# A change to a kernel

A Trainium2 kernel in raw Bass. Each change is traced through the code before it is run; then its result is given, and at the end why.

## The inputs

The reference program's inputs, by name, type and shape:

~~~text
x: float32 [128, 128, 256]
ctx_1024: float32 [128, 128, 256]
mask_1x1xSxS2_ik0: int32 [1, 1, 128, 128]
g_xattn: float32 [1]
g_ffn: float32 [1]
L0_xattn_Wv: float32 [256, 256]
L0_xattn_bv: float32 [256]
L0_xattn_Wk: float32 [256, 256]
L0_xattn_bk: float32 [256]
L0_xattn_Wq: float32 [256, 256]
L0_xattn_bq: float32 [256]
L0_xattn_Wo: float32 [256, 256]
L0_xattn_bo: float32 [256]
L0_ffn_weight: float32 [256, 256]
L0_ffn_aux_weight1: float32 [256, 256]
L0_ffn_aux_weight2: float32 [256, 256]
L0_ffn_bias: float32 [256]
~~~

## The kernel

This version passes the check below. Parts that the changes do not touch are left out, as marked.

~~~python
from contextlib import ExitStack
import concourse.bass as bass
from concourse import mybir
F32 = mybir.dt.float32
F32R = mybir.dt.float32r
I32 = mybir.dt.int32
ACT = mybir.ActivationFunctionType
ALU = mybir.AluOpType
AX = mybir.AxisListType
P = 128
E = 256
KT = E // P
H = 16
D = E // H
HT = P // D
G = 4
GROUPS = H // G
PAIR = 2
TOK = PAIR * P
UNITS = PAIR * GROUPS
SLOT = 2 * D
EPS = 1e-5
FAR = 2.0 ** 100
def gated_xattn_block(nc, x, ctx, mask, g_xattn, g_ffn, Wv, bv, Wk, bk, Wq, bq, Wo, bo,
                      W1, W2, W3, b_ffn, out):
    N = x.shape[0]
    NP = N // PAIR
    BODY = 4
# ... lines 29 to 31 left out
    with ExitStack() as stack:
        def sb(name, shape, dt=F32):
            return stack.enter_context(nc.sbuf_tensor(name, shape, dt))
        def psum(name, shape):
            return stack.enter_context(nc.psum_tensor(name, shape, F32))
        def sem(name):
            return stack.enter_context(nc.semaphore(name))
# ... lines 39 to 41 left out
        wq_raw, wk_raw, wv_raw = (sb(n, [P, KT, E]) for n in ("wq_raw", "wk_raw", "wv_raw"))
        wq_s, wk_s, wv_s, wo_s, wf_s = (sb(n, [P, 2, KT, E], F32R) for n in ("wq_s", "wk_s", "wv_s", "wo_s", "wf_s"))
        wo_raw, w1_s, w2_s, w3_s = (sb(n, [P, KT, E]) for n in ("wo_raw", "w1_s", "w2_s", "w3_s"))
        wo_g = sb("wo_g", [P, KT, E])
        wq_neg = sb("wq_neg", [P, KT, E])
        bq_neg = sb("bq_neg", [P, KT])
        wT_s = sb("wT_s", [P, KT, E])
        w23_s = sb("w23_s", [P, KT, E])
        w123_s = sb("w123_s", [P, KT, E])
        bq_s, bk_s, bv_s = (sb(n, [P, KT]) for n in ("bq_s", "bk_s", "bv_s"))
        bo_raw = sb("bo_raw", [1, E])
        bv_wide = sb("bv_wide", [P, KT, P])
        bo_g = sb("bo_g", [P, E])
        bf_raw = sb("bf_raw", [1, E])
        bf_low = sb("bf_low", [1, E], F32R)
        bf_rows = sb("bf_rows", [P, E], F32R)
# ... lines 58 to 60 left out
        ones_row = sb("ones_row", [1, P])
# ... lines 62 to 64 left out
        ctx_in = [sb(f"ctx_in{i}", [P, PAIR, E]) for i in range(2)]
        xn = sb("xn", [P, PAIR, E])
        xT = sb("xT", [P, 2, KT, TOK], F32R)
        cT = sb("cT", [P, 2, KT, TOK], F32R)
        qT = [sb(f"qT{i}", [P, 2, KT, TOK], F32R) for i in range(2)]
        kT = sb("kT", [P, 2, KT, TOK], F32R)
        k_blocks = [sb(f"k_blocks{i}", [P, 2 * KT, HT, TOK], F32R) for i in range(2)]
        v_gap = [sb(f"v_gap{i}", [P, PAIR, H // 2, 3, D]) for i in range(2)]
        y = [sb(f"y{i}", [P, PAIR, E]) for i in range(2)]
        yn = sb("yn", [P, PAIR, E])
        yT = sb("yT", [P, 2, KT, TOK], F32R)
        th = sb("th", [P, PAIR, E])
        res = [sb(f"res{i}", [P, PAIR, E]) for i in range(2)]
        stat6 = sb("stat6", [P, 2, PAIR, 6])
        stat2 = sb("stat2", [P, 2, PAIR, 2])
# ... lines 80 to 88 left out
        ps_s = [psum(f"ps_s{i}", [P, G, P]) for i in range(2)]
        ps_attT = [psum(f"ps_attT{i}", [P, G, P]) for i in range(2)]
        ps_a = psum("ps_a", [P, KT, TOK])
        ps_m = [psum(f"ps_m{i}", [P, 512]) for i in range(3)]
        STEPS = ("xT", "yT", "v", "o", "q", "cT", "f", "k")
        BANK = {name: i % len(ps_m) for i, name in enumerate(STEPS)}
        first_landed = sem("first_landed")
        later_landed = sem("later_landed")
        consts_ready = sem("consts_ready")
        setup_pe = sem("setup_pe")
        setup_act = sem("setup_act")
        setup_dve = sem("setup_dve")
        x_landed = [sem(f"x_landed{i}") for i in range(BODY)]
        ctx_landed = [sem(f"ctx_landed{i}") for i in range(2)]
        blocks_landed = [sem(f"blocks_landed{i}") for i in range(2)]
        out_stored = [sem(f"out_stored{i}") for i in range(2)]
        (stat1_ready, xn_ready, xT_done, xT_high, xT_ready, cT_done, cT_high, cT_ready, k_done,
         k_high, k_ready, q_done, q_high, q_ready, v_done, v_ready, s_done, negs_ready, probs_ready,
# ... lines 107 to 114 left out
             "th_ready", "res_ready", "dve_step", "pool_step", "ln_constants", "x_biased", "bias_landed"))
        CONSTS = 7
        FIRST, LATER = 16 * 9, 16 * 6
        (SETUP_HIGH, SETUP_LOW, SETUP_Q, W2_T, W23, W1_T, W123, OUT_BIAS, LATER_HIGH, BF_LOW, LATER_LOW) = range(1, 12)
        block = stack.enter_context(nc.Block())
        class Pair:
            def __init__(self, quot, rem):
                self.quot, self.rem = quot + rem // BODY if rem // BODY else quot, rem % BODY
                self.n = self.quot * BODY + self.rem if self.rem else self.quot * BODY
                self.known = isinstance(self.n, int)
            def times(self, per, plus):
                return self.quot * (BODY * per) + (self.rem * per + plus)
            def lap(self, ring, per):
                return self.quot * (BODY // ring * per) + (self.rem // ring + 1) * per
            def back(self, k):
                return Pair(self.quot, self.rem - k)
            def exists(self):
                return not self.known or 0 <= self.n < NP
        def turns(eng, body):
            for t in range(BODY):
                body(Pair(0, t))
            with eng.Fori(1, NP // BODY - 1) as i:
                for r in range(BODY):
                    body(Pair(i, r))
            for t in range(NP - BODY, NP + 3):
                body(Pair(t // BODY, t % BODY))
        def wait(eng, semaphore, value):
            if not isinstance(value, int) or value > 0:
                eng.wait_ge(semaphore, value)
        def unit(b, u):
            return b.back(-(u // UNITS)), u % UNITS
        BY_ACT = (2, 3, 7)
        BY_DVE = tuple(u for u in range(UNITS) if u not in BY_ACT)
        def copied(b, u):
            for semaphore, units in ((attT_by_act, BY_ACT), (attT_by_dve, BY_DVE)):
                if u in units:
                    return semaphore, b.times(len(units), units.index(u) + 1)
        @block.sync
        def _(sp):
            def load_weight(dst, src, landed):
                sp.dma_start(dst[:], src.rearrange("(k p) n -> p k n", p=P)).then_inc(landed, 16)
            def load_column(dst, src, landed):
                sp.dma_start(dst[:], src.rearrange("(k p) -> p k", p=P), allow_slow_non_contiguous=True).then_inc(landed, 16)
            def load_first():
                for dst, src in ((wk_raw, Wk), (wv_raw, Wv), (wq_raw, Wq)):
                    load_weight(dst, src, first_landed)
                for dst, src in ((bk_s, bk), (bq_s, bq), (bv_s, bv)):
                    load_column(dst, src, first_landed)
                for j, src in enumerate((g_xattn, g_ffn)):
                    sp.dma_start(gates[:, j:j + 1], src.rearrange("(a n) -> a n", a=1).to_broadcast([P, 1])).then_inc(first_landed, 16)
                sp.dma_start(mask_i[:], mask[0, 0]).then_inc(first_landed, 16)
            def load_later():
                for dst, src in ((w2_s, W2), (w3_s, W3), (w1_s, W1), (wo_raw, Wo)):
                    load_weight(dst, src, later_landed)
                for dst, src in ((bo_raw, bo), (bf_raw, b_ffn)):
                    sp.dma_start(dst[:], src.rearrange("(a n) -> a n", a=1)).then_inc(later_landed, 16)
            def early(value, most):
                return value if isinstance(value, int) else sp.snap(value, min_val=0, max_val=most)
            def load_x(p):
                n = early(p.n, NP - 1)
                wait(sp, y_ready, p.times(1, -3))
                sp.dma_start(x_in[p.rem][:], x_v[:, bass.ds(n, 1)].rearrange("s p b e -> s (p b) e")).then_inc(x_landed[p.rem], 16)
            def load_ctx(p):
                n = early(p.n, NP - 1)
                wait(sp, cT_done, p.times(1, -1))
                sp.dma_start(ctx_in[p.rem % 2][:], ctx_v[:, bass.ds(n, 1)].rearrange("s p b e -> s (p b) e")).then_inc(ctx_landed[p.rem % 2], 16)
            def spread(p):
                sp.wait_ge(k_ready, p.times(1, 1))
                for h in range(HT):
                    rows = slice(h * D, (h + 1) * D)
                    sp.dma_start(k_blocks[p.rem % 2][rows, :, h, :].bitcast(F32),
                                 kT[rows, :, :, :].rearrange("d a m n -> d (a m) n").bitcast(F32)).then_inc(blocks_landed[p.rem % 2], 16)
            def store(p):
                n, written = early(p.n, NP - 1), early(p.times(1, 1), NP)
                sp.wait_ge(res_ready, written)
                sp.dma_start(out_v[:, bass.ds(n, 1)].rearrange("s p b e -> s (p b) e"), res[p.rem % 2][:]).then_inc(out_stored[p.rem % 2], 16)
            def body(t):
                if t.known and t.n == 0:
                    load_ctx(t)
                    load_x(t)
                    load_first()
                    load_ctx(t.back(-1))
                    load_x(t.back(-1))
                    load_later()
                    sp.wait_ge(consts_ready, CONSTS)
                    spread(t)
                if t.known and t.n == 1:
                    sp.wait_ge(setup_dve, BF_LOW)
                    sp.dma_start(bf_rows[1:2, :].bitcast(F32), bf_low[:].bitcast(F32)).then_inc(bias_landed, 16)
                if t.back(-2).exists():
                    load_ctx(t.back(-2))
                if t.back(-2).exists():
                    load_x(t.back(-2))
                if t.back(3).exists():
                    store(t.back(3))
                if t.back(-1).exists():
                    spread(t.back(-1))
            turns(sp, body)
            for o in out_stored:
                sp.wait_ge(o, 16 * (NP // 2))
        @block.gpsimd
        def _(pool):
# ... lines 217 to 241 left out
            def normalise(which, dst, src, ready, i):
                j = which * PAIR + i
                nc.gpsimd.tensor_scalar(dst[:, i, :], src[:, i, :], ln_t[:, 1, j:j + 1], ln_t[:, 4, j:j + 1],
                                        ALU.mult, ALU.add).then_inc(ready, 1)
            RSTD = 9
# ... lines 247 to 285 left out
            turns(pool, body)
        @block.tensor
        def _(pe):
            read_by = {"xT": (xT_ready, 0), "v": (v_ready, 0), "q": (q_ready, 0), "o": (y_ready, 2), "f": (th_ready, 3),
                       "cT": (cT_ready, -1), "yT": (yT_ready, 3), "k": (k_ready, -1)}
            def bank_of(name, t):
                k, turn, bank = STEPS.index(name), t, BANK[name]
                while True:
                    k -= 1
                    if k < 0:
                        k, turn = len(STEPS) - 1, turn.back(1)
                    if turn.known and turn.n < -1:
                        return ps_m[bank]
                    semaphore, lag = read_by[STEPS[k]]
                    if BANK[STEPS[k]] == bank and turn.back(lag).exists():
                        pe.wait_ge(semaphore, turn.back(lag).times(1, 1))
                        return ps_m[bank]
# ... lines 303 to 307 left out
            PARTS = ((0, 0), (0, 1), (1, 0))
            def project_T(dst, w, src):
                for m in range(KT):
                    terms = [(k, a, b) for k in range(KT) for a, b in PARTS]
                    for n, (k, a, b) in enumerate(terms):
                        last = nc.tensor.matmul(dst[:, m * TOK:(m + 1) * TOK], w[:, a, k, m * P:(m + 1) * P], src[:, b, k, :],
                                                start=(n == 0), stop=(n == len(terms) - 1))
                return last
            def project(dst, src, w, bias=None):
                for i in range(PAIR):
                    o = dst[:, i * E:(i + 1) * E]
                    if bias is not None:
                        nc.tensor.matmul(o, ones_sq[:], bias[:], start=True, stop=False)
                    terms = [(k, a, b) for k in range(KT) for a, b in PARTS]
                    for n, (k, a, b) in enumerate(terms):
                        last = nc.tensor.matmul(o, src[:, a, k, i * P:(i + 1) * P], w[:, b, k, :],
                                                start=(n == 0 and bias is None), stop=(n == len(terms) - 1))
                return last
            def setup(stage):
# ... lines 327 to 350 left out
                if stage == 4:
                    o = ps_a[:, 0, :]
                    nc.tensor.matmul(o, ones_row[:], bo_raw[:], start=True, stop=False)
                    for k in range(KT):
                        last = nc.tensor.matmul(o, bv_wide[:, k, :], wo_raw[:, k, :], start=False, stop=(k == KT - 1))
                    last.then_inc(setup_pe, 1)
            def scores(b, u):
                n, m, odd = u // GROUPS, u % GROUPS // 2, u % 2
                if u == 0:
                    pe.wait_ge(q_ready, b.times(1, 1))
                    pe.wait_ge(blocks_landed[b.rem % 2], b.lap(2, 16 * HT))
                wait(pe, negs_ready, b.times(UNITS, u - 1))
                for i, (a, c) in enumerate(PARTS):
                    last = nc.tensor.matmul(ps_s[u % 2][:], qT[b.rem % 2][:, a, m, n * P:(n + 1) * P],
                                            k_blocks[b.rem % 2][:, c * KT + m, odd:HT:2, n * P:(n + 1) * P],
                                            start=(i == 0), stop=(i == len(PARTS) - 1))
                last.then_inc(s_done, 1)
            def transpose_weights(b, u):
                pe.wait_ge(att_ready, b.times(UNITS, u + 1))
                before = unit(b, u - 2)
                if before[0].exists():
                    pe.wait_ge(*copied(*before))
                for j in range(G):
                    last = nc.tensor.transpose(ps_attT[u % 2][:, j, :], att[u % 2][:, j, :], ident[:])
                last.then_inc(attT_done, 1)
# ... lines 376 to 386 left out
            def body(t):
                nxt, b, c, d = t.back(-1), t.back(1), t.back(2), t.back(3)
                def ahead(u):
                    pair, unit_ahead = unit(b, u + 3)
                    if pair.exists():
                        scores(pair, unit_ahead)
                def attend(u):
                    pair, unit_before = unit(b, u - 1)
                    if pair.exists():
                        weigh_values(pair, unit_before)
                    if b.exists():
                        transpose_weights(b, u)
                    if t.known and t.n == 0:
                        setup(u)
                def step(name, pair, ready, count, work, done):
                    if pair.exists():
                        dst = bank_of(name, t)
                        pe.wait_ge(ready, count)
                        work(dst).then_inc(done, 1)
                def pair_of(src):
                    return lambda dst: transposes(dst, [src[:, i, :] for i in range(PAIR)])
                if t.known and t.n == 0:
                    pe.wait_ge(consts_ready, 3)
                    pe.wait_ge(ctx_landed[0], 16)
                    pair_of(ctx_in[0])(ps_m[BANK["cT"]]).then_inc(cT_done, 1)
                    pe.wait_ge(cT_ready, 1)
                    pe.wait_ge(setup_dve, SETUP_Q)
                    project_T(ps_m[BANK["k"]], wk_s, cT).then_inc(k_done, 1)
                ahead(0)
                step("xT", t, xn_ready, t.times(PAIR, PAIR), pair_of(xn), xT_done)
                attend(0)
                ahead(1)
                step("yT", d, yn_ready, d.times(PAIR, PAIR), pair_of(yn), yT_done)
                step("v", t, cT_ready, t.times(1, 1), lambda dst: project(dst, cT, wv_s), v_done)
                attend(1)
                ahead(2)
                if t.known and t.n == 2:
                    pe.wait_ge(setup_dve, LATER_LOW)
                    pe.wait_ge(bias_landed, 16)
                step("o", c, aT_ready, c.times(1, 1), lambda dst: project(dst, aT, wo_s), o_done)
                attend(2)
                ahead(3)
                step("q", t, xT_ready, t.times(1, 1), lambda dst: project_T(dst, wq_s, xT), q_done)
                attend(3)
                ahead(4)
                step("cT", nxt, ctx_landed[nxt.rem % 2], nxt.lap(2, 16), pair_of(ctx_in[nxt.rem % 2]), cT_done)
                attend(4)
                ahead(5)
                step("f", d, yT_ready, d.times(1, 1), lambda dst: project(dst, yT, wf_s, bf_rows), f_done)
                attend(5)
                ahead(6)
                step("k", nxt, cT_ready, nxt.times(1, 1), lambda dst: project_T(dst, wk_s, cT), k_done)
                attend(6)
                ahead(7)
                attend(7)
            turns(pe, body)
        @block.scalar
        def _(act):
            act.wait_ge(first_landed, FIRST)
            nc.scalar.activation(tgates[:], gates[:], ACT.Tanh).then_inc(setup_act, 1)
            def flat(a):
                return a[:].rearrange("p a b -> p (a b)")
            def high(dst, src, done, count, free, freed, ready, bias=None):
                act.wait_ge(done, count)
                wait(act, free, freed)
                src = src[:] if len(src.shape) == 2 else flat(src)
                if bias is None:
                    last = nc.scalar.activation(dst[:, 0].rearrange("p k n -> p (k n)"), src, ACT.Copy)
                else:
                    for m in range(KT):
                        last = nc.scalar.activation(dst[:, 0, m, :], src[:, m * TOK:(m + 1) * TOK], ACT.Identity, bias=bias[:, m:m + 1])
                last.then_inc(ready, 1)
            def expo(b, u):
                act.wait_ge(negs_ready, b.times(UNITS, u + 1))
                wait(act, att_ready, b.times(UNITS, u - 3))
                for j in range(G):
                    last = nc.scalar.activation(probs[u % 4][:, j, :], negs[u % 2][:, j, :], ACT.Exp, scale=-1.0,
                                                bias=neg_max[u % 2][:, j:j + 1], accum_out=den[u % 4][:, j:j + 1])
                last.then_inc(probs_ready, 1)
            def copy_weights(b, u):
                act.wait_ge(attT_done, b.times(UNITS, u + 1))
                wait(act, pv_done, b.times(UNITS, u - 1))
                nc.scalar.activation(flat(attT[u % 2]), flat(ps_attT[u % 2]), ACT.Copy).then_inc(attT_by_act, 1)
            def high_of_ctx(p):
                high(cT, ps_m[BANK["cT"]], cT_done, p.times(1, 1), v_done, p.times(1, 0), cT_high)
            def high_of_k(p):
                wait(act, s_done, p.times(UNITS, -UNITS))
                if not p.known or p.n > 0:
                    act.wait_ge(blocks_landed[(p.rem - 1) % 2], p.back(1).lap(2, 16 * HT))
                high(kT, ps_m[BANK["k"]], k_done, p.times(1, 1), cT_ready, p.times(1, 0), k_high, bk_s)
            def body(t):
                nxt, b, c, d = t.back(-1), t.back(1), t.back(2), t.back(3)
                if t.known and t.n == 0:
                    high_of_ctx(t)
                    high_of_k(t)
                for u in range(UNITS):
                    if u == 1 and c.exists():
                        high(aT, ps_a, pv_done, c.times(UNITS, UNITS), o_done, c.times(1, 0), aT_high)
                    if unit(b, u - 1)[0].exists() and (u - 1) % UNITS in BY_ACT:
                        copy_weights(*unit(b, u - 1))
                    if unit(b, u + 2)[0].exists():
                        expo(*unit(b, u + 2))
                    if u == 0 and t.exists():
                        high(xT, ps_m[BANK["xT"]], xT_done, t.times(1, 1), q_done, t.times(1, 0), xT_high)
                    if u == 1 and d.exists():
                        high(yT, ps_m[BANK["yT"]], yT_done, d.times(1, 1), f_done, d.times(1, 0), yT_high)
                    if u == 1 and t.exists():
                        act.wait_ge(v_done, t.times(1, 1))
                        wait(act, pv_done, t.times(UNITS, -UNITS))
                        nc.scalar.activation(v_gap[t.rem % 2][:, :, :, 0:3:2, :].rearrange("p b a z d -> p (b a) z d"),
                                             ps_m[BANK["v"]][:].rearrange("p (a z d) -> p a z d", z=2, d=D), ACT.Copy).then_inc(v_ready, 1)
                    if u == 3 and t.exists():
                        high(qT[t.rem % 2], ps_m[BANK["q"]], q_done, t.times(1, 1), xT_ready, t.times(1, 0), q_high, bq_neg)
                    if u == 4 and nxt.exists():
                        high_of_ctx(nxt)
                    if u == 5 and d.exists():
                        act.wait_ge(f_done, d.times(1, 1))
                        wait(act, res_ready, d.times(1, 0))
                        nc.scalar.activation(flat(th), ps_m[BANK["f"]][:], ACT.Tanh).then_inc(th_ready, 1)
                    if u == 6 and nxt.exists():
                        high_of_k(nxt)
            turns(act, body)
        @block.vector
        def _(dve):
            def flat(a):
                return a.rearrange("p k n -> p (k n)")
            def setup_first():
                nc.vector.memset(stat2[:].rearrange("p a b c -> p (a b c)"), 1.0)
                dve.wait_ge(first_landed, FIRST)
                nc.vector.tensor_scalar(wq_neg[:], wq_raw[:], -float(D) ** -0.5, None, ALU.mult)
                nc.vector.tensor_scalar(bq_neg[:], bq_s[:], -float(D) ** -0.5, None, ALU.mult)
                nc.vector.tensor_copy(bv_wide[:], bv_s[:].unsqueeze(2).to_broadcast([P, KT, P]))
                for dst, src in ((wk_s, wk_raw), (wv_s, wv_raw)):
                    last = nc.vector.tensor_copy(flat(dst[:, 0]), flat(src[:]))
                last.then_inc(setup_dve, 1)
                dve.wait_ge(setup_dve, SETUP_HIGH)
                nc.vector.tensor_copy(flat(wq_s[:, 0]), flat(wq_neg[:]))
                for dst, src in ((wk_s, wk_raw), (wv_s, wv_raw)):
                    last = nc.vector.tensor_tensor(flat(dst[:, 1]), flat(src[:]), flat(dst[:, 0]), ALU.subtract)
                last.then_inc(setup_dve, 1)
                dve.wait_ge(setup_dve, SETUP_LOW)
                nc.vector.tensor_scalar(far[:], mask_i[:], 0, FAR, ALU.is_equal, ALU.mult)
                nc.vector.tensor_tensor(flat(wq_s[:, 1]), flat(wq_neg[:]), flat(wq_s[:, 0]), ALU.subtract).then_inc(setup_dve, 1)
            def setup_products(stage):
                if stage < 4:
                    dst, src = ((wT_s, ps_attT[0]), (w23_s, ps_attT[1]), (wT_s, ps_attT[0]), (w123_s, ps_attT[1]))[stage]
                    dve.wait_ge(setup_pe, stage + 1)
                    nc.vector.tensor_copy(flat(dst[:]), flat(src[:])).then_inc(setup_dve, 1)
                if stage == 4:
                    dve.wait_ge(setup_act, 1)
                    dve.wait_ge(setup_pe, 5)
                    nc.vector.tensor_scalar(flat(wo_g[:]), flat(wo_raw[:]), tgates[:, 0:1], None, ALU.mult)
                    nc.vector.tensor_scalar(bo_g[:], ps_a[:, 0, :], tgates[:, 0:1], None, ALU.mult).then_inc(setup_dve, 1)
            def setup_later(stage):
                weights = ((wo_s, wo_g), (wf_s, w123_s))
                if stage == 0:
                    dve.wait_ge(setup_dve, OUT_BIAS)
                    nc.vector.tensor_copy(bf_rows[0:1, :], bf_raw[:])
                    for dst, src in weights:
                        last = nc.vector.tensor_copy(flat(dst[:, 0]), flat(src[:]))
                    last.then_inc(setup_dve, 1)
                if stage == 1:
                    dve.wait_ge(setup_dve, LATER_HIGH)
                    nc.vector.tensor_tensor(bf_low[:], bf_raw[:], bf_rows[0:1, :], ALU.subtract).then_inc(setup_dve, 1)
                    for dst, src in weights:
                        last = nc.vector.tensor_tensor(flat(dst[:, 1]), flat(src[:]), flat(dst[:, 0]), ALU.subtract)
                    last.then_inc(setup_dve, 1)
# ... lines 554 to 558 left out
            def copy_weights(b, u):
                dve.wait_ge(attT_done, b.times(UNITS, u + 1))
                wait(dve, pv_done, b.times(UNITS, u - 1))
                nc.vector.tensor_copy(flat(attT[u % 2][:]), flat(ps_attT[u % 2][:])).then_inc(attT_by_dve, 1)
            def low(dst, src, high_ready, count, ready, bias=None):
                dve.wait_ge(high_ready, count)
                src = src[:] if len(src.shape) == 2 else flat(src[:])
                if bias is None:
                    last = nc.vector.tensor_tensor(flat(dst[:, 1]), src, flat(dst[:, 0]), ALU.subtract)
                else:
                    for m in range(KT):
                        last = nc.vector.scalar_tensor_tensor(dst[:, 1, m, :], src[:, m * TOK:(m + 1) * TOK], bias[:, m:m + 1],
                                                              dst[:, 0, m, :], ALU.add, ALU.subtract)
                last.then_inc(ready, 1)
            def low_of_ctx(p):
                low(cT, ps_m[BANK["cT"]], cT_high, p.times(1, 1), cT_ready)
            def low_of_k(p):
                low(kT, ps_m[BANK["k"]], k_high, p.times(1, 1), k_ready, bk_s)
            def stats(which, src):
                for i in range(PAIR):
                    last = nc.vector.bn_stats(stat6[:, which, i, :], src[:, i, :])
                last.then_inc(dve_step, 1)
            def moments(which, ready):
                for i in range(PAIR):
                    last = nc.vector.bn_aggr(stat2[:, which, i, :], stat6[:, which, i, :])
                last.then_inc(ready, 1)
            def stats_of_x(p):
                dve.wait_ge(x_landed[p.rem], p.lap(BODY, 16))
                wait(dve, xn_ready, p.times(PAIR, 0))
                stats(0, x_in[p.rem])
            def body(t):
                nxt, b, c, d = t.back(-1), t.back(1), t.back(2), t.back(3)
                taken = min(t.n + (t.n > 0), NP) + max(0, t.n - 2) if t.known else t.times(2, -1)
                if t.known and t.n == 0:
                    setup_first()
                    stats_of_x(t)
                    taken = 1
                    dve.wait_ge(dve_step, taken)
                    moments(0, stat1_ready)
                    low_of_ctx(t)
                    low_of_k(t)
                for u in range(UNITS):
                    x_taken, y_taken = u == 1 and nxt.exists(), u == 4 and c.exists()
                    if x_taken or y_taken:
                        taken = taken + 1
                        dve.wait_ge(dve_step, taken)
                    coming = unit(b, u + 2)
                    if coming[0].exists():
                        dve.wait_ge(s_done, coming[0].times(UNITS, coming[1] + 1))
                    if b.exists():
                        dve.wait_ge(probs_ready, b.times(UNITS, u + 1))
                        nc.vector.reciprocal(den_r[u % 4][:], den[u % 4][:]).then_inc(den_ready, 1)
                    if coming[0].exists():
# ... lines 612 to 617 left out
                        moments(0, stat1_ready)
                    if y_taken:
                        moments(1, stat2_ready)
                    if u == 0 and nxt.exists():
                        stats_of_x(nxt)
                    if u == 1 and t.exists():
                        low(xT, ps_m[BANK["xT"]], xT_high, t.times(1, 1), xT_ready)
                    if u == 2 and d.exists():
                        low(yT, ps_m[BANK["yT"]], yT_high, d.times(1, 1), yT_ready)
                    if u == 3 and c.exists():
                        dve.wait_ge(x_biased, c.times(1, 1))
                        dve.wait_ge(o_done, c.times(1, 1))
                        nc.vector.tensor_tensor(flat(y[c.rem % 2][:]), ps_m[BANK["o"]][:], flat(x_in[c.rem][:]),
                                                ALU.add).then_inc(y_ready, 1)
                        wait(dve, yn_ready, c.times(PAIR, 0))
                        dve.wait_ge(y_ready, c.times(1, 1))
                        stats(1, y[c.rem % 2])
                    if u == 4 and t.exists():
                        low(qT[t.rem % 2], ps_m[BANK["q"]], q_high, t.times(1, 1), q_ready, bq_neg)
                    if u == 5 and nxt.exists():
                        low_of_ctx(nxt)
                    if u == 6 and d.exists():
                        dve.wait_ge(th_ready, d.times(1, 1))
                        wait(dve, out_stored[d.rem % 2], d.lap(2, 16) - 16)
                        nc.vector.scalar_tensor_tensor(flat(res[d.rem % 2][:]), flat(th[:]), tgates[:, 1:2], flat(y[d.rem % 2][:]),
                                                       ALU.mult, ALU.add).then_inc(res_ready, 1)
                    if u == 7 and nxt.exists():
                        low_of_k(nxt)
                    if t.known and t.n == 0:
                        setup_products(u)
                    if t.known and t.n == 1 and u in (3, 4):
                        setup_later(u - 3)
            turns(dve, body)
_INS = ["x", "ctx_1024", "mask_1x1xSxS2_ik0", "g_xattn", "g_ffn", "L0_xattn_Wv", "L0_xattn_bv", "L0_xattn_Wk",
        "L0_xattn_bk", "L0_xattn_Wq", "L0_xattn_bq", "L0_xattn_Wo", "L0_xattn_bo", "L0_ffn_weight",
        "L0_ffn_aux_weight1", "L0_ffn_aux_weight2", "L0_ffn_bias"]
def kernel(**inputs):
# ... lines 655 to 659 left out
    for name in _INS:
        a = np.ascontiguousarray(inputs[name])
        arrays[f"in_{name}"] = a
        args.append(nc.dram_tensor(f"in_{name}", a.shape, mybir.dt.from_np(a.dtype), kind="ExternalInput").ap())
    shape = np.shape(inputs["x"])
    args.append(nc.dram_tensor("out_0", shape, F32, kind="ExternalOutput").ap())
# ... lines 666 to 669 left out
~~~

## The check

Each version is built for the chip and then run in the instruction-level simulator with its race detector on. The run must end, and the outputs must be finite and agree with the reference within bounds. A version can fail by a data race, a semaphore race, a deadlock, NaN or inf, wrong values, a read of memory that it has not written, or a refusal by the build. The simulator fills memory that was never written with NaN and refuses most reads of bytes that still belong to an earlier tile.

## Change 1, to the kernel above

~~~diff
--- before.py
+++ after.py
@@ -14,6 +14,7 @@
 D = E // H
 HT = P // D
 G = 4
+HALF = P // 2
 GROUPS = H // G
 PAIR = 2
 TOK = PAIR * P
@@ -43,12 +44,13 @@
         wq_s, wk_s, wv_s, wo_s, wf_s = (sb(n, [P, 2, KT, E], F32R) for n in ("wq_s", "wk_s", "wv_s", "wo_s", "wf_s"))
         wo_raw, w1_s, w2_s, w3_s = (sb(n, [P, KT, E]) for n in ("wo_raw", "w1_s", "w2_s", "w3_s"))
         wo_g = sb("wo_g", [P, KT, E])
-        wq_neg = sb("wq_neg", [P, KT, E])
-        bq_neg = sb("bq_neg", [P, KT])
+        wq_neg, wk_sorted = sb("wq_neg", [P, KT, E]), sb("wk_sorted", [P, KT, E])
+        bqk_raw, bqk_sorted = sb("bqk_raw", [1, 2, E]), sb("bqk_sorted", [1, 2, E])
+        bqk = sb("bqk", [P, 2, KT])
         wT_s = sb("wT_s", [P, KT, E])
         w23_s = sb("w23_s", [P, KT, E])
         w123_s = sb("w123_s", [P, KT, E])
-        bq_s, bk_s, bv_s = (sb(n, [P, KT]) for n in ("bq_s", "bk_s", "bv_s"))
+        bv_s = sb("bv_s", [P, KT])
         bo_raw = sb("bo_raw", [1, E])
         bv_wide = sb("bv_wide", [P, KT, P])
         bo_g = sb("bo_g", [P, E])
@@ -66,8 +68,9 @@
         xn = sb("xn", [P, PAIR, E])
         xT = sb("xT", [P, 2, KT, TOK], F32R)
         cT = sb("cT", [P, 2, KT, TOK], F32R)
-        qT = [sb(f"qT{i}", [P, 2, KT, TOK], F32R) for i in range(2)]
+        qT = sb("qT", [P, 2, KT, TOK], F32R)
         kT = sb("kT", [P, 2, KT, TOK], F32R)
+        q_parts = [sb(f"q_parts{i}", [P, 2, KT, TOK], F32R) for i in range(2)]
         k_blocks = [sb(f"k_blocks{i}", [P, 2 * KT, HT, TOK], F32R) for i in range(2)]
         v_gap = [sb(f"v_gap{i}", [P, PAIR, H // 2, 3, D]) for i in range(2)]
         y = [sb(f"y{i}", [P, PAIR, E]) for i in range(2)]
@@ -90,7 +93,7 @@
         ps_attT = [psum(f"ps_attT{i}", [P, G, P]) for i in range(2)]
         ps_a = psum("ps_a", [P, KT, TOK])
         ps_m = [psum(f"ps_m{i}", [P, 512]) for i in range(3)]
-        STEPS = ("xT", "yT", "v", "o", "q", "cT", "f", "k")
+        STEPS = ("v", "cT", "q", "o", "k", "yT", "f", "xT")
         BANK = {name: i % len(ps_m) for i, name in enumerate(STEPS)}
         first_landed = sem("first_landed")
         later_landed = sem("later_landed")
@@ -100,6 +103,7 @@
         setup_dve = sem("setup_dve")
         x_landed = [sem(f"x_landed{i}") for i in range(BODY)]
         ctx_landed = [sem(f"ctx_landed{i}") for i in range(2)]
+        q_landed = [sem(f"q_landed{i}") for i in range(2)]
         blocks_landed = [sem(f"blocks_landed{i}") for i in range(2)]
         out_stored = [sem(f"out_stored{i}") for i in range(2)]
         (stat1_ready, xn_ready, xT_done, xT_high, xT_ready, cT_done, cT_high, cT_ready, k_done,
@@ -115,7 +119,8 @@
              "th_ready", "res_ready", "dve_step", "pool_step", "ln_constants", "x_biased", "bias_landed"))
         CONSTS = 7
         FIRST, LATER = 16 * 9, 16 * 6
-        (SETUP_HIGH, SETUP_LOW, SETUP_Q, W2_T, W23, W1_T, W123, OUT_BIAS, LATER_HIGH, BF_LOW, LATER_LOW) = range(1, 12)
+        (SORTED, SETUP_HIGH, SETUP_LOW, SETUP_Q, BIAS_QK, W2_T, W23, W1_T, W123, OUT_BIAS, LATER_HIGH, BF_LOW,
+         LATER_LOW) = range(1, 14)
         block = stack.enter_context(nc.Block())
         class Pair:
             def __init__(self, quot, rem):
@@ -153,13 +158,12 @@
         def _(sp):
             def load_weight(dst, src, landed):
                 sp.dma_start(dst[:], src.rearrange("(k p) n -> p k n", p=P)).then_inc(landed, 16)
-            def load_column(dst, src, landed):
-                sp.dma_start(dst[:], src.rearrange("(k p) -> p k", p=P), allow_slow_non_contiguous=True).then_inc(landed, 16)
             def load_first():
                 for dst, src in ((wk_raw, Wk), (wv_raw, Wv), (wq_raw, Wq)):
                     load_weight(dst, src, first_landed)
-                for dst, src in ((bk_s, bk), (bq_s, bq), (bv_s, bv)):
-                    load_column(dst, src, first_landed)
+                for i, src in enumerate((bq, bk)):
+                    sp.dma_start(bqk_raw[:, i, :], src.rearrange("(a n) -> a n", a=1)).then_inc(first_landed, 16)
+                sp.dma_start(bv_s[:], bv.rearrange("(k p) -> p k", p=P), allow_slow_non_contiguous=True).then_inc(first_landed, 16)
                 for j, src in enumerate((g_xattn, g_ffn)):
                     sp.dma_start(gates[:, j:j + 1], src.rearrange("(a n) -> a n", a=1).to_broadcast([P, 1])).then_inc(first_landed, 16)
                 sp.dma_start(mask_i[:], mask[0, 0]).then_inc(first_landed, 16)
@@ -184,6 +188,17 @@
                     rows = slice(h * D, (h + 1) * D)
                     sp.dma_start(k_blocks[p.rem % 2][rows, :, h, :].bitcast(F32),
                                  kT[rows, :, :, :].rearrange("d a m n -> d (a m) n").bitcast(F32)).then_inc(blocks_landed[p.rem % 2], 16)
+                for h in range(HT):
+                    rows, other = slice(h * D, (h + 1) * D), (h + HT // 2) % HT * D
+                    sp.dma_start(k_blocks[p.rem % 2][other:other + D, 0:KT, h, :].bitcast(F32),
+                                 kT[rows, 0, :, :].bitcast(F32)).then_inc(blocks_landed[p.rem % 2], 16)
+            def spread_q(p):
+                sp.wait_ge(q_ready, p.times(1, 1))
+                for odd in range(2):
+                    own, other = slice(odd * HALF, (odd + 1) * HALF), slice((1 - odd) * HALF, (2 - odd) * HALF)
+                    for part, rows in ((0, own), (1, other)):
+                        sp.dma_start(q_parts[p.rem % 2][rows, odd, :, :].bitcast(F32),
+                                     qT[own, part, :, :].bitcast(F32)).then_inc(q_landed[p.rem % 2], 16)
             def store(p):
                 n, written = early(p.n, NP - 1), early(p.times(1, 1), NP)
                 sp.wait_ge(res_ready, written)
@@ -203,12 +218,14 @@
                     sp.dma_start(bf_rows[1:2, :].bitcast(F32), bf_low[:].bitcast(F32)).then_inc(bias_landed, 16)
                 if t.back(-2).exists():
                     load_ctx(t.back(-2))
+                if t.exists():
+                    spread_q(t)
                 if t.back(-2).exists():
                     load_x(t.back(-2))
+                if t.back(-1).exists():
+                    spread(t.back(-1))
                 if t.back(3).exists():
                     store(t.back(3))
-                if t.back(-1).exists():
-                    spread(t.back(-1))
             turns(sp, body)
             for o in out_stored:
                 sp.wait_ge(o, 16 * (NP // 2))
@@ -286,7 +303,7 @@
             turns(pool, body)
         @block.tensor
         def _(pe):
-            read_by = {"xT": (xT_ready, 0), "v": (v_ready, 0), "q": (q_ready, 0), "o": (y_ready, 2), "f": (th_ready, 3),
+            read_by = {"xT": (xT_ready, -1), "v": (v_ready, 0), "q": (q_ready, 0), "o": (y_ready, 2), "f": (th_ready, 3),
                        "cT": (cT_ready, -1), "yT": (yT_ready, 3), "k": (k_ready, -1)}
             def bank_of(name, t):
                 k, turn, bank = STEPS.index(name), t, BANK[name]
@@ -357,13 +374,13 @@
             def scores(b, u):
                 n, m, odd = u // GROUPS, u % GROUPS // 2, u % 2
                 if u == 0:
-                    pe.wait_ge(q_ready, b.times(1, 1))
-                    pe.wait_ge(blocks_landed[b.rem % 2], b.lap(2, 16 * HT))
+                    pe.wait_ge(q_landed[b.rem % 2], b.lap(2, 16 * 4))
+                    pe.wait_ge(blocks_landed[b.rem % 2], b.lap(2, 16 * 2 * HT))
                 wait(pe, negs_ready, b.times(UNITS, u - 1))
-                for i, (a, c) in enumerate(PARTS):
-                    last = nc.tensor.matmul(ps_s[u % 2][:], qT[b.rem % 2][:, a, m, n * P:(n + 1) * P],
-                                            k_blocks[b.rem % 2][:, c * KT + m, odd:HT:2, n * P:(n + 1) * P],
-                                            start=(i == 0), stop=(i == len(PARTS) - 1))
+                for part in range(2):
+                    last = nc.tensor.matmul(ps_s[u % 2][:], q_parts[b.rem % 2][:, odd, m, n * P:(n + 1) * P],
+                                            k_blocks[b.rem % 2][:, part * KT + m, odd * G:(odd + 1) * G, n * P:(n + 1) * P],
+                                            start=(part == 0), stop=(part == 1))
                 last.then_inc(s_done, 1)
             def transpose_weights(b, u):
                 pe.wait_ge(att_ready, b.times(UNITS, u + 1))
@@ -409,15 +426,23 @@
                     pe.wait_ge(consts_ready, 3)
                     pe.wait_ge(ctx_landed[0], 16)
                     pair_of(ctx_in[0])(ps_m[BANK["cT"]]).then_inc(cT_done, 1)
+                    pe.wait_ge(setup_dve, SORTED)
+                    for i in range(2):
+                        for m in range(KT):
+                            last = nc.tensor.matmul(ps_a[:, 0, i * KT + m:i * KT + m + 1], bqk_sorted[:, i, m * P:(m + 1) * P],
+                                                    ones_row[:, 0:1], start=True, stop=True)
+                    last.then_inc(setup_pe, 1)
                     pe.wait_ge(cT_ready, 1)
+                    pe.wait_ge(xn_ready, PAIR)
+                    pair_of(xn)(ps_m[BANK["xT"]]).then_inc(xT_done, 1)
                     pe.wait_ge(setup_dve, SETUP_Q)
                     project_T(ps_m[BANK["k"]], wk_s, cT).then_inc(k_done, 1)
                 ahead(0)
-                step("xT", t, xn_ready, t.times(PAIR, PAIR), pair_of(xn), xT_done)
+                step("v", t, cT_ready, t.times(1, 1), lambda dst: project(dst, cT, wv_s), v_done)
                 attend(0)
                 ahead(1)
-                step("yT", d, yn_ready, d.times(PAIR, PAIR), pair_of(yn), yT_done)
-                step("v", t, cT_ready, t.times(1, 1), lambda dst: project(dst, cT, wv_s), v_done)
+                step("cT", nxt, ctx_landed[nxt.rem % 2], nxt.lap(2, 16), pair_of(ctx_in[nxt.rem % 2]), cT_done)
+                step("q", t, xT_ready, t.times(1, 1), lambda dst: project_T(dst, wq_s, xT), q_done)
                 attend(1)
                 ahead(2)
                 if t.known and t.n == 2:
@@ -426,18 +451,18 @@
                 step("o", c, aT_ready, c.times(1, 1), lambda dst: project(dst, aT, wo_s), o_done)
                 attend(2)
                 ahead(3)
-                step("q", t, xT_ready, t.times(1, 1), lambda dst: project_T(dst, wq_s, xT), q_done)
+                step("k", nxt, cT_ready, nxt.times(1, 1), lambda dst: project_T(dst, wk_s, cT), k_done)
                 attend(3)
                 ahead(4)
-                step("cT", nxt, ctx_landed[nxt.rem % 2], nxt.lap(2, 16), pair_of(ctx_in[nxt.rem % 2]), cT_done)
+                step("yT", d, yn_ready, d.times(PAIR, PAIR), pair_of(yn), yT_done)
                 attend(4)
                 ahead(5)
-                step("f", d, yT_ready, d.times(1, 1), lambda dst: project(dst, yT, wf_s, bf_rows), f_done)
                 attend(5)
                 ahead(6)
-                step("k", nxt, cT_ready, nxt.times(1, 1), lambda dst: project_T(dst, wk_s, cT), k_done)
+                step("f", d, yT_ready, d.times(1, 1), lambda dst: project(dst, yT, wf_s, bf_rows), f_done)
                 attend(6)
                 ahead(7)
+                step("xT", nxt, xn_ready, nxt.times(PAIR, PAIR), pair_of(xn), xT_done)
                 attend(7)
             turns(pe, body)
         @block.scalar
@@ -470,71 +495,87 @@
             def high_of_ctx(p):
                 high(cT, ps_m[BANK["cT"]], cT_done, p.times(1, 1), v_done, p.times(1, 0), cT_high)
             def high_of_k(p):
-                wait(act, s_done, p.times(UNITS, -UNITS))
                 if not p.known or p.n > 0:
-                    act.wait_ge(blocks_landed[(p.rem - 1) % 2], p.back(1).lap(2, 16 * HT))
-                high(kT, ps_m[BANK["k"]], k_done, p.times(1, 1), cT_ready, p.times(1, 0), k_high, bk_s)
+                    act.wait_ge(blocks_landed[(p.rem - 1) % 2], p.back(1).lap(2, 16 * 2 * HT))
+                high(kT, ps_m[BANK["k"]], k_done, p.times(1, 1), cT_ready, p.times(1, 0), k_high, bqk[:, 1, :])
+            def high_of_q(p):
+                if not p.known or p.n > 0:
+                    act.wait_ge(q_landed[(p.rem - 1) % 2], p.back(1).lap(2, 16 * 4))
+                high(qT, ps_m[BANK["q"]], q_done, p.times(1, 1), xT_ready, p.times(1, 0), q_high, bqk[:, 0, :])
+            def high_of_x(p):
+                high(xT, ps_m[BANK["xT"]], xT_done, p.times(1, 1), q_done, p.times(1, 0), xT_high)
             def body(t):
                 nxt, b, c, d = t.back(-1), t.back(1), t.back(2), t.back(3)
                 if t.known and t.n == 0:
                     high_of_ctx(t)
+                    high_of_x(t)
+                    act.wait_ge(setup_dve, BIAS_QK)
                     high_of_k(t)
                 for u in range(UNITS):
                     if u == 1 and c.exists():
                         high(aT, ps_a, pv_done, c.times(UNITS, UNITS), o_done, c.times(1, 0), aT_high)
                     if unit(b, u - 1)[0].exists() and (u - 1) % UNITS in BY_ACT:
                         copy_weights(*unit(b, u - 1))
+                    if u == 2 and t.exists():
+                        high_of_q(t)
+                    if u == 4 and nxt.exists():
+                        high_of_k(nxt)
+                    if u == 7 and d.exists():
+                        act.wait_ge(f_done, d.times(1, 1))
+                        wait(act, res_ready, d.times(1, 0))
+                        nc.scalar.activation(flat(th), ps_m[BANK["f"]][:], ACT.Tanh).then_inc(th_ready, 1)
                     if unit(b, u + 2)[0].exists():
                         expo(*unit(b, u + 2))
                     if u == 0 and t.exists():
-                        high(xT, ps_m[BANK["xT"]], xT_done, t.times(1, 1), q_done, t.times(1, 0), xT_high)
-                    if u == 1 and d.exists():
-                        high(yT, ps_m[BANK["yT"]], yT_done, d.times(1, 1), f_done, d.times(1, 0), yT_high)
-                    if u == 1 and t.exists():
                         act.wait_ge(v_done, t.times(1, 1))
                         wait(act, pv_done, t.times(UNITS, -UNITS))
                         nc.scalar.activation(v_gap[t.rem % 2][:, :, :, 0:3:2, :].rearrange("p b a z d -> p (b a) z d"),
                                              ps_m[BANK["v"]][:].rearrange("p (a z d) -> p a z d", z=2, d=D), ACT.Copy).then_inc(v_ready, 1)
-                    if u == 3 and t.exists():
-                        high(qT[t.rem % 2], ps_m[BANK["q"]], q_done, t.times(1, 1), xT_ready, t.times(1, 0), q_high, bq_neg)
-                    if u == 4 and nxt.exists():
+                    if u == 1 and nxt.exists():
                         high_of_ctx(nxt)
-                    if u == 5 and d.exists():
-                        act.wait_ge(f_done, d.times(1, 1))
-                        wait(act, res_ready, d.times(1, 0))
-                        nc.scalar.activation(flat(th), ps_m[BANK["f"]][:], ACT.Tanh).then_inc(th_ready, 1)
-                    if u == 6 and nxt.exists():
-                        high_of_k(nxt)
+                    if u == 4 and d.exists():
+                        high(yT, ps_m[BANK["yT"]], yT_done, d.times(1, 1), f_done, d.times(1, 0), yT_high)
+                    if u == 7 and nxt.exists():
+                        high_of_x(nxt)
             turns(act, body)
         @block.vector
         def _(dve):
             def flat(a):
                 return a.rearrange("p k n -> p (k n)")
             def setup_first():
-                nc.vector.memset(stat2[:].rearrange("p a b c -> p (a b c)"), 1.0)
                 dve.wait_ge(first_landed, FIRST)
-                nc.vector.tensor_scalar(wq_neg[:], wq_raw[:], -float(D) ** -0.5, None, ALU.mult)
-                nc.vector.tensor_scalar(bq_neg[:], bq_s[:], -float(D) ** -0.5, None, ALU.mult)
+                def sort(dst, src, odd):
+                    return (dst.rearrange("p k (m z f) -> p (k m) z f", m=KT, z=2)[:, :, odd, :].rearrange("p a (j d) -> p a j d", d=D),
+                            src.rearrange("p k (m j z d) -> p (k m) j z d", m=KT, z=2, d=D)[:, :, :, odd, :])
+                for odd in range(2):
+                    nc.vector.tensor_copy(*sort(bqk_sorted[:, 1:2, :], bqk_raw[:, 1:2, :], odd))
+                    last = nc.vector.tensor_scalar(*sort(bqk_sorted[:, 0:1, :], bqk_raw[:, 0:1, :], odd), -float(D) ** -0.5, None, ALU.mult)
+                    nc.vector.tensor_copy(*sort(wk_sorted[:], wk_raw[:], odd))
+                    last = nc.vector.tensor_scalar(*sort(wq_neg[:], wq_raw[:], odd), -float(D) ** -0.5, None, ALU.mult)
+                last.then_inc(setup_dve, 1)
+                dve.wait_ge(setup_dve, SORTED)
                 nc.vector.tensor_copy(bv_wide[:], bv_s[:].unsqueeze(2).to_broadcast([P, KT, P]))
-                for dst, src in ((wk_s, wk_raw), (wv_s, wv_raw)):
+                for dst, src in ((wk_s, wk_sorted), (wv_s, wv_raw)):
                     last = nc.vector.tensor_copy(flat(dst[:, 0]), flat(src[:]))
                 last.then_inc(setup_dve, 1)
                 dve.wait_ge(setup_dve, SETUP_HIGH)
                 nc.vector.tensor_copy(flat(wq_s[:, 0]), flat(wq_neg[:]))
-                for dst, src in ((wk_s, wk_raw), (wv_s, wv_raw)):
+                for dst, src in ((wk_s, wk_sorted), (wv_s, wv_raw)):
                     last = nc.vector.tensor_tensor(flat(dst[:, 1]), flat(src[:]), flat(dst[:, 0]), ALU.subtract)
                 last.then_inc(setup_dve, 1)
                 dve.wait_ge(setup_dve, SETUP_LOW)
                 nc.vector.tensor_scalar(far[:], mask_i[:], 0, FAR, ALU.is_equal, ALU.mult)
                 nc.vector.tensor_tensor(flat(wq_s[:, 1]), flat(wq_neg[:]), flat(wq_s[:, 0]), ALU.subtract).then_inc(setup_dve, 1)
+                dve.wait_ge(setup_pe, 1)
+                nc.vector.tensor_copy(flat(bqk[:]), ps_a[:, 0, 0:2 * KT]).then_inc(setup_dve, 1)
             def setup_products(stage):
                 if stage < 4:
                     dst, src = ((wT_s, ps_attT[0]), (w23_s, ps_attT[1]), (wT_s, ps_attT[0]), (w123_s, ps_attT[1]))[stage]
-                    dve.wait_ge(setup_pe, stage + 1)
+                    dve.wait_ge(setup_pe, stage + 2)
                     nc.vector.tensor_copy(flat(dst[:]), flat(src[:])).then_inc(setup_dve, 1)
                 if stage == 4:
                     dve.wait_ge(setup_act, 1)
-                    dve.wait_ge(setup_pe, 5)
+                    dve.wait_ge(setup_pe, 6)
                     nc.vector.tensor_scalar(flat(wo_g[:]), flat(wo_raw[:]), tgates[:, 0:1], None, ALU.mult)
                     nc.vector.tensor_scalar(bo_g[:], ps_a[:, 0, :], tgates[:, 0:1], None, ALU.mult).then_inc(setup_dve, 1)
             def setup_later(stage):
@@ -573,7 +614,10 @@
             def low_of_ctx(p):
                 low(cT, ps_m[BANK["cT"]], cT_high, p.times(1, 1), cT_ready)
             def low_of_k(p):
-                low(kT, ps_m[BANK["k"]], k_high, p.times(1, 1), k_ready, bk_s)
+                wait(dve, s_done, p.times(UNITS, -UNITS))
+                low(kT, ps_m[BANK["k"]], k_high, p.times(1, 1), k_ready, bqk[:, 1, :])
+            def low_of_x(p):
+                low(xT, ps_m[BANK["xT"]], xT_high, p.times(1, 1), xT_ready)
             def stats(which, src):
                 for i in range(PAIR):
                     last = nc.vector.bn_stats(stat6[:, which, i, :], src[:, i, :])
@@ -590,12 +634,14 @@
                 nxt, b, c, d = t.back(-1), t.back(1), t.back(2), t.back(3)
                 taken = min(t.n + (t.n > 0), NP) + max(0, t.n - 2) if t.known else t.times(2, -1)
                 if t.known and t.n == 0:
-                    setup_first()
+                    nc.vector.memset(stat2[:].rearrange("p a b c -> p (a b c)"), 1.0)
                     stats_of_x(t)
                     taken = 1
                     dve.wait_ge(dve_step, taken)
                     moments(0, stat1_ready)
+                    setup_first()
                     low_of_ctx(t)
+                    low_of_x(t)
                     low_of_k(t)
                 for u in range(UNITS):
                     x_taken, y_taken = u == 1 and nxt.exists(), u == 4 and c.exists()
@@ -618,12 +664,14 @@
                         moments(0, stat1_ready)
                     if y_taken:
                         moments(1, stat2_ready)
+                    if u == 0 and t.exists() and not (t.known and t.n == 0):
+                        low_of_x(t)
                     if u == 0 and nxt.exists():
                         stats_of_x(nxt)
-                    if u == 1 and t.exists():
-                        low(xT, ps_m[BANK["xT"]], xT_high, t.times(1, 1), xT_ready)
-                    if u == 2 and d.exists():
-                        low(yT, ps_m[BANK["yT"]], yT_high, d.times(1, 1), yT_ready)
+                    if u == 2 and t.exists():
+                        low(qT, ps_m[BANK["q"]], q_high, t.times(1, 1), q_ready, bqk[:, 0, :])
+                    if u == 2 and nxt.exists():
+                        low_of_ctx(nxt)
                     if u == 3 and c.exists():
                         dve.wait_ge(x_biased, c.times(1, 1))
                         dve.wait_ge(o_done, c.times(1, 1))
@@ -632,17 +680,15 @@
                         wait(dve, yn_ready, c.times(PAIR, 0))
                         dve.wait_ge(y_ready, c.times(1, 1))
                         stats(1, y[c.rem % 2])
-                    if u == 4 and t.exists():
-                        low(qT[t.rem % 2], ps_m[BANK["q"]], q_high, t.times(1, 1), q_ready, bq_neg)
-                    if u == 5 and nxt.exists():
-                        low_of_ctx(nxt)
-                    if u == 6 and d.exists():
+                    if u == 4 and nxt.exists():
+                        low_of_k(nxt)
+                    if u == 5 and d.exists():
+                        low(yT, ps_m[BANK["yT"]], yT_high, d.times(1, 1), yT_ready)
+                    if u == 7 and d.exists():
                         dve.wait_ge(th_ready, d.times(1, 1))
                         wait(dve, out_stored[d.rem % 2], d.lap(2, 16) - 16)
                         nc.vector.scalar_tensor_tensor(flat(res[d.rem % 2][:]), flat(th[:]), tgates[:, 1:2], flat(y[d.rem % 2][:]),
                                                        ALU.mult, ALU.add).then_inc(res_ready, 1)
-                    if u == 7 and nxt.exists():
-                        low_of_k(nxt)
                     if t.known and t.n == 0:
                         setup_products(u)
                     if t.known and t.n == 1 and u in (3, 4):
~~~

### Trace

1. The diff, in order.
   - `HALF` is added.
   - `wk_sorted`, `bqk_raw`, `bqk_sorted` and `bqk` replace `bq_neg`, `bq_s` and `bk_s`.
   - `qT` becomes a single buffer. `q_parts` has two.
   - `STEPS` is reordered, so `BANK` changes over the three `ps_m` banks.
   - `q_landed` is added, and the `setup_dve` names are renumbered to 1..13.
   - SP: the bias loads change, `spread` gains eight DMAs, `spread_q` is new, and `store` moves last.
   - PE: `read_by["xT"]` gets lag -1, `scores` uses two matmuls, the prologue gains bias matmuls and xT transposes, and the steps are reordered.
   - ACT: `high_of_q` and `high_of_x` are new, the `s_done` wait leaves `high_of_k`, and the units are moved.
   - DVE: the weights are sorted, `bqk` is copied from `ps_a`, `setup_pe` thresholds rise by one, `low_of_x` is new, `low_of_k` takes the `s_done` wait, and the units are moved.

2. Does the space still fit? Printed growth is 2 KiB (`wk_sorted`), 4 KiB (the two bias rows) and a net 4 KiB (q buffers), against tiny removals. `k_blocks` is 4*8*256*4 = 32768 bytes each. Several allocations (lines 58-60, 62-64, 80-88) are left out, so the total cannot be formed. A residual risk of refusal stays open.

3. Do the counters agree? `load_first` issues 3 weights, 2 bias rows, 1 `bv`, 2 gates and 1 mask, which is 9 DMAs and matches `FIRST`. DVE increments `setup_dve` at the sort (1), high (2), low (3), `wq_s` low (4), `bqk` (5), products (6..9), `OUT_BIAS` (10), then 11, 12 and 13. `LATER_LOW` = 13 agrees. `setup_pe` is 1 for the bias, then `stage + 2` gives 2..5, then 6. The five products follow the bias, so this is consistent.

4. Is the head sort right? The source splits as (m j z d) = 2,4,2,16, and the destination as (m z f) = 2,2,64. Head m*8 + 2j + odd lands in half `odd`, slot j. `scores` reads `odd * G:(odd + 1) * G`, the same four heads as the old `odd:HT:2`. Each operand is the partition dim plus three free dims, at most [4, 4, 16].

5. Is the packed product right? For odd=0, `q_parts` rows 0-63 hold q high and rows 64-127 hold q low from `qT[own, 1]`. Block h=1 has k high at rows 16-31 and, with `other` = 5*16 = 80, at rows 80-95. Those rows hold q low of rows 16-31. Part 0 gives qh*kh + ql*kh. Part 1 reads k low at own rows only, the other rows keeping whatever the unseen initial fill put there, and gives qh*kl. For odd=1, h=4 gives `other` = 0, which also matches. The three products of `PARTS` are kept.

6. Are the moved DVE instructions ordered? The `stat2` memset now precedes `stats_of_x`, whose last instruction increments `dve_step`. `dve.wait_ge(dve_step, taken)` stands before `moments`, and Vector is a strict FIFO with the memset ahead of that increment. This place closes.

7. Are the spreads protected? `low_of_k(p)` waits `s_done` at 8p-8, meaning all scores of pair p-2, before `k_ready` releases `spread(p)` into `k_blocks[p % 2]`. ACT overwrites `kT` only after `blocks_landed` of p-1 at 16*16 per lap; 8+8 DMAs give that. `spread_q` has four DMAs, matching `16 * 4`, and `high_of_q` waits for the previous pair's. `q_parts[p % 2]` was last read by scores of p-2, issued in turn p-1, ahead of the q step of turn p on PE, which leads to `q_ready`. That closes too.

8. Can the prologue hang? PE does the cT transposes, waits `SORTED`, runs the four bias matmuls (`setup_pe` 1), then waits `cT_ready` 1. DVE needs `setup_pe` 1 before it reaches `low_of_ctx`, and PE supplies it first. ACT does `high_of_ctx`, then `high_of_x`, then waits `BIAS_QK`. DVE supplies 5 before `low_of_ctx`. No cycle shows. The Pool part that produces `xn_ready` is left out.

9. Which banks do the steps have now? Indices modulo 3: v 0, cT 1, q 2, o 0, k 1, yT 2, f 0, xT 1. So cT, k and xT share `ps_m[1]`.

10. Does the loop respect that? For `cT` in turn t, `bank_of` passes v and reaches xT of turn t-1 with lag -1, so it waits `xT_ready` at t+1. For k it meets q first (bank 2), then cT (bank 1), and waits `cT_ready`. For xT it passes f and yT and meets k, waiting `k_ready`. At t=0 the cT step waits `xT_ready` 1. The loop's order is cT, k, xT, and each is guarded.

11. Does the prologue respect it? Its order is cT, xT, k, without `bank_of`. PE waits `cT_ready` 1 before the xT transposes, so cT's readers are finished. Then:
    `pair_of(xn)(ps_m[BANK["xT"]]).then_inc(xT_done, 1)`
    `pe.wait_ge(setup_dve, SETUP_Q)`
    `project_T(ps_m[BANK["k"]], wk_s, cT).then_inc(k_done, 1)`
    Both targets are `ps_m[1]`. The readers of xT there are ACT in `high_of_x(0)`, which waits `xT_done` 1 and reads all 512 columns, and DVE in `low_of_x(0)`, which waits `xT_high` 1 and reads the same bank.

12. Could `SETUP_Q` order those reads before the k matmuls? DVE reaches 4 inside `setup_first`, before `low_of_ctx` and `low_of_x`. PE's earlier `cT_ready` wait already implies it, since `low_of_ctx` follows `setup_first`. So that wait passes at once. `xn_ready` comes from Pool before the transposes. No `xT_high` or `xT_ready` wait stands between the transposes and `project_T`.

13. What happens at run time? `xT_done` fires when the last transpose completes. ACT begins reading bank 1 while PE immediately writes k into it with `start=True`. DVE's subtraction reads still later, after ACT's increment. The Trainium skill says that two engines on one PSUM bank and quadrant at once raise a collision, and that guarding by bank is the author's job. Here the addresses overlap as well, so even without simultaneous cycles the read and overwrite are unordered. xT would also hold k data, hence wrong q values, but that is downstream.

14. Do the remaining places add an earlier fault? The bias matmuls write four columns of `ps_a`. DVE copies them after `setup_pe` 1, before `cT_ready`, long before stage 4 writes `ps_a`. `ones_row` is written in unseen lines, with PE having waited `consts_ready` 3; nothing printed settles which constants those are. Any fault there is only possible.

15. Weighing. The prologue overwrite of `ps_m[1]` exists on every schedule, since no semaphore path joins `high_of_x(0)` or `low_of_x(0)` to the first k projection. It occurs before any output is stored. The space sum and the unseen `ones_row` writer are weaker possibilities. The forecast is a data race on the shared PSUM bank between PE's k projection and the ACT and DVE reads of xT.

Verdict before the run: it fails with a data race (chance of passing: 4 in 100).

### Result

The version failed with a data race.

~~~text
PsumBankConflict: PSUM bank conflict (core 0): Activation READ(ps_m1) and the earlier PE WRITE(ps_m1) both use PSUM bank 6, partitions 0-31, and nothing orders them: the earlier instruction is PE instruction #14 and engine Activation is only synchronized with PE instructions through #12.
Prior Instruction I-1392 :  PE Matmult out=[dt.float32@ps_m1_set:[[512, 128], [1, 256]]] in=[dt.float32r@cT_set+512:[[1024, 128], [1, 256]], dt.float32r@wk_s_set:[[1024, 128], [1, 128]]] start_tensor_calc=False stop_tensor_calc=False tile_size=(128, 128) tile_position=(0, 0) 
Current Instruction I-4095 : ACT Activation wait:S[xT_done]>=1 out=[dt.float32r@xT_set:[[1024, 128], [1, 512]]] in=[dt.float32@ps_m1_set:[[512, 128], [1, 512]], 0, 1, 0] func=ActivationFunctionType.Copy  update:S[xT_high]++1
~~~

## Trying a fix

Steps 11 to 13 found it: PE #14 is the prologue k projection, xT ends at #12, and ACT's `xT_high` activation still reads `ps_m1`, bank 6. Step 10 missed its sequel: turn 0's cT step awaits `xT_ready`, although prologue k wrote that bank last. Both readers need waits.

~~~diff
--- before.py
+++ after.py
@@ -437,5 +437,7 @@
                     pair_of(xn)(ps_m[BANK["xT"]]).then_inc(xT_done, 1)
                     pe.wait_ge(setup_dve, SETUP_Q)
+                    pe.wait_ge(xT_ready, 1)
                     project_T(ps_m[BANK["k"]], wk_s, cT).then_inc(k_done, 1)
+                    pe.wait_ge(k_ready, 1)
                 ahead(0)
                 step("v", t, cT_ready, t.times(1, 1), lambda dst: project(dst, cT, wv_s), v_done)
~~~

The first wait puts k's writes after both xT readers; the second keeps turn 0's cT transposes behind both k readers. ACT and DVE reach ctx, x and k in that order and need no later PE work, so neither wait closes a cycle. No count or space total changes. The risk left is a later fault hidden by this stop, such as a moved step whose Pool partner is left out, or wrong values from the packed scores. Chance of passing: 77 in 100.

The patched version passed the check.

The pass confirms that the patched order suffices in the simulator, and it was not run on a chip. It does not prove the `k_ready` wait on its own, since no run tried either wait alone. The patch cures the fault and keeps the whole change. It gives up overlap in the prologue: the k projection now waits for xT's readers, and turn 0's v projection for k's. That xT ends at #12 rests on the left-out `transposes`.

## Why change 1 failed

The order that the code lacks decides the case: a step's writes to a `ps_m` bank have to follow every read of the step that the bank held before, in the quadrants written, here all four. The Trainium skill's rule on two engines in one bank and quadrant, together with the overlapping columns, means a chip can be harmed too (not run).

In the earlier kernel xT and k sat at indices 0 and 7, in banks 0 and 1, and xT was written only through `bank_of`. The next user of k's bank was turn 0's q step, for which `bank_of` found `k_ready` 1. That helper takes the last step before the present one in `STEPS` as the bank's last writer, so a prologue that runs in another order defeats it.

The trace in hindsight. The forecast of a data race was right, and steps 11 to 13 decided it.

Step 10 is false in "each is guarded": `bank_of` sends turn 0's cT step to `xT_ready` 1, while the prologue wrote k into that bank after xT. No run showed that second gap, which is read from the printed code; the waits of `setup(0)`, which PE runs before that cT step, are left out. Step 10 is also false in "For k it meets q first (bank 2)": walking down from index 4 it meets `o` first (index 3, bank 0), then `q`, then `cT`. The wait it finds there, `cT_ready`, is unchanged.

The space doubt of step 2 is settled, as the failing version was built and reached the race detector, and the doubt about `ones_row` in step 14 by the patched version, which passed with those lines kept. Steps 5, 8 and 14 touched left-out lines and said so or left them open.

To carry over. When PSUM steps are assigned to banks by a reordered list, recompute the banks and check every write issued outside the guarding helper, such as a prologue, for an order, by its own wait or through earlier ones, after all readers of the previous contents of that bank in the quadrants written. Check too that the helper's first use of that bank is ordered after the readers of the step that the prologue ran last in it.
